# Rebalancing the context-projection quarters over the steps of the first half, with the stage-store, residual-staging and copy order moved to match

A Trainium2 kernel in raw Bass, reviewed for correctness before it was run.

## The reference

~~~python
import numpy as np
import jax
import jax.numpy as jnp
def _softmax(x, axis=-1):
    return jax.nn.softmax(x, axis=axis)
def _gelu(x):
    return jax.nn.gelu(x, approximate=True)
def _silu(x):
    return jax.nn.silu(x)
def _sigmoid(x):
    return jax.nn.sigmoid(x)
def _layernorm(x, axis=-1, eps=1e-05):
    m = jnp.mean(x, axis=axis, keepdims=True)
    v = jnp.var(x, axis=axis, keepdims=True)
    return (x - m) / jnp.sqrt(v + eps)
def _scatter_add(tgt, idx, src, axis=0):
    return tgt.at[idx].add(src)
def _segment_sum(src, seg, n):
    return jax.ops.segment_sum(src, seg, n)
kernel_name = 'mk_decoder_postln_d1_seqx_r2_06634d'
def setup_inputs(seed: int=0):
    np.random.seed(seed)
    _w = jnp.asarray
    def _rec_inputs():
        import jax
        import jax.numpy as jnp
        _rk = jax.random.key(seed)
        x = 2.818e-05 + 1 * jax.random.normal(jax.random.fold_in(_rk, 1), (8, 512, 512), jnp.float32)
        _lenS = 512 - jax.random.randint(jax.random.fold_in(_rk, 7), (8,), 0, max(1, 512 // 4) + 1, jnp.int32)
        _lenS2 = 512 - jax.random.randint(jax.random.fold_in(_rk, 8), (8,), 0, max(1, 512 // 4) + 1, jnp.int32)
        _ctx_2048P = jax.random.normal(jax.random.fold_in(_rk, 11), (8, 16, 1024), jnp.float32)
        _ctx_2048c = jax.random.dirichlet(jax.random.fold_in(_rk, 511), 0.3 * jnp.ones((16,), jnp.float32), (8, 512))
        _ctx_2048t = jnp.einsum('bsk,bkd->bsd', _ctx_2048c, _ctx_2048P)
        _ctx_2048t = _ctx_2048t * jax.lax.rsqrt(jnp.mean(jnp.square(_ctx_2048t)) + 1e-12) * 0.953939
        ctx_2048 = -0.000125008 + 0.999885 * (_ctx_2048t + 0.3 * jax.random.normal(jax.random.fold_in(_rk, 611), (8, 512, 1024), jnp.float32))
        _validS = jnp.arange(512)[None, :] < _lenS[:, None]
        _validS2 = jnp.arange(512)[None, :] < _lenS2[:, None]
        _causal = jnp.tril(jnp.ones((512, 512), dtype=bool))
        mask_BxS2_fk1 = jnp.where(jnp.broadcast_to(_validS2[:, :], (8, 512)), 1.0, 0.0).astype(jnp.float32)
        return (x, ctx_2048, mask_BxS2_fk1)
    x, ctx_2048, mask_BxS2_fk1 = _rec_inputs()
    def _L0_attn_setup():
        import jax, jax.numpy as jnp
        import numpy as np
        T, B, E, H = (512, 2, 512, 16)
        D = E // H
        R = 2 * T - 1
        def _rel_shift(x):
            b, h, q, r = x.shape
            zp = jnp.zeros((b, h, q, 1), x.dtype)
            xp = jnp.concatenate([zp, x], axis=3)
            xp = xp.reshape(b, h, r + 1, q)[:, :, 1:, :]
            return xp.reshape(b, h, q, r)
        key = jax.random.key(seed)
        ks = jax.random.split(key, 8)
        std = (2.0 / (E + E)) ** 0.5
        return {'x': jax.random.normal(ks[0], (T, B, E), jnp.float32), 'pos': jax.random.normal(ks[1], (R, 1, E), jnp.float32), 'in_proj_weight': jax.random.normal(ks[2], (3 * E, E), jnp.float32) * std, 'in_proj_bias': jnp.zeros((3 * E,), jnp.float32), 'pos_proj_weight': jax.random.normal(ks[3], (E, E), jnp.float32) * std, 'pos_proj_bias': jnp.zeros((E,), jnp.float32), 'out_proj_weight': jax.random.normal(ks[4], (E, E), jnp.float32) * std, 'out_proj_bias': jnp.zeros((E,), jnp.float32), 'r_w_bias': jax.random.normal(ks[5], (H, D), jnp.float32) * 0.02, 'r_r_bias': jax.random.normal(ks[6], (H, D), jnp.float32) * 0.02}
    _L0_attn_all = _L0_attn_setup()
    _L0_attn_in = {k: v for k, v in _L0_attn_all.items() if k in ('pos', 'in_proj_weight', 'in_proj_bias', 'pos_proj_weight', 'pos_proj_bias', 'out_proj_weight', 'out_proj_bias', 'r_w_bias', 'r_r_bias')}
    del _L0_attn_all
    def _L0_xattn_setup():
        import jax, jax.numpy as jnp
        import numpy as np
        B, S, T = (32, 256, 256)
        SRC_SIZE, TGT_SIZE, OUT_SIZE, NUM_HEAD = (1024, 512, 512, 8)
        HEAD_DIM = OUT_SIZE // NUM_HEAD
        key = jax.random.key(seed)
        ks = jax.random.split(key, 12)
        src = jax.random.normal(ks[0], (B, S, SRC_SIZE), dtype=jnp.float32)
        tgt = jax.random.normal(ks[1], (B, T, TGT_SIZE), dtype=jnp.float32)
        src_mask = (jax.random.uniform(ks[2], (B, S)) > 0.3).astype(jnp.float32)
        src_mask = src_mask.at[:, 0].set(1.0)
        tgt_mask = (jax.random.uniform(ks[3], (B, T)) > 0.3).astype(jnp.float32)
        tgt_mask = tgt_mask.at[:, 0].set(1.0)
        def lin(k, out_f, in_f):
            return jax.random.normal(k, (out_f, in_f), dtype=jnp.float32) / np.sqrt(in_f)
        W_src = lin(ks[4], 2 * OUT_SIZE, SRC_SIZE)
        b_src = jnp.zeros((2 * OUT_SIZE,), jnp.float32)
        W_tgt = lin(ks[5], OUT_SIZE, TGT_SIZE)
        b_tgt = jnp.zeros((OUT_SIZE,), jnp.float32)
        W_out = lin(ks[6], OUT_SIZE, OUT_SIZE + TGT_SIZE)
        b_out = jnp.zeros((OUT_SIZE,), jnp.float32)
        return {'src': src, 'tgt': tgt, 'src_mask': src_mask, 'tgt_mask': tgt_mask, 'W_src': W_src, 'b_src': b_src, 'W_tgt': W_tgt, 'b_tgt': b_tgt, 'W_out': W_out, 'b_out': b_out}
    _L0_xattn_all = _L0_xattn_setup()
    _L0_xattn_in = {k: v for k, v in _L0_xattn_all.items() if k in ('W_src', 'b_src', 'W_tgt', 'b_tgt', 'W_out', 'b_out')}
    del _L0_xattn_all
    def _L0_ffn_setup():
        import jax, jax.numpy as jnp
        import numpy as np
        EXP_W, MAN_W = (4, 3)
        EXP_MAC, MAN_MAC = (5, 10)
        B, S, D = (8, 1024, 512)
        H = 4 * D
        def float_quantize(x, exp, man):
            bias = 2 ** (exp - 1) - 1
            min_exp = 1 - bias
            max_val = (2.0 - 2.0 ** (-man)) * 2.0 ** bias
            ax = jnp.abs(x)
            e = jnp.floor(jnp.log2(jnp.where(ax > 0, ax, 1.0)))
            e = jnp.maximum(e, float(min_exp))
            scale = jnp.exp2(e - man)
            q = jnp.round(x / scale) * scale
            q = jnp.where(jnp.abs(q) > max_val, jnp.sign(x) * jnp.inf, q)
            return jnp.where(ax == 0, x, q)
        key = jax.random.key(seed)
        k = jax.random.split(key, 5)
        return {'x': jax.random.normal(k[0], (B, S, D), dtype=jnp.float32), 'w1': jax.random.normal(k[1], (H, D), dtype=jnp.float32) * 0.02, 'b1': jax.random.normal(k[2], (H,), dtype=jnp.float32) * 0.02, 'w2': jax.random.normal(k[3], (D, H), dtype=jnp.float32) * 0.02, 'b2': jax.random.normal(k[4], (D,), dtype=jnp.float32) * 0.02}
    _L0_ffn_all = _L0_ffn_setup()
    _L0_ffn_in = {k: v for k, v in _L0_ffn_all.items() if k in ('w1', 'b1', 'w2', 'b2')}
    del _L0_ffn_all
    return {'x': x, 'ctx_2048': ctx_2048, 'mask_BxS2_fk1': mask_BxS2_fk1, 'L0_attn_pos': _L0_attn_in['pos'], 'L0_attn_in_proj_weight': _L0_attn_in['in_proj_weight'], 'L0_attn_in_proj_bias': _L0_attn_in['in_proj_bias'], 'L0_attn_pos_proj_weight': _L0_attn_in['pos_proj_weight'], 'L0_attn_pos_proj_bias': _L0_attn_in['pos_proj_bias'], 'L0_attn_out_proj_weight': _L0_attn_in['out_proj_weight'], 'L0_attn_out_proj_bias': _L0_attn_in['out_proj_bias'], 'L0_attn_r_w_bias': _L0_attn_in['r_w_bias'], 'L0_attn_r_r_bias': _L0_attn_in['r_r_bias'], 'L0_xattn_W_src': _L0_xattn_in['W_src'], 'L0_xattn_b_src': _L0_xattn_in['b_src'], 'L0_xattn_W_tgt': _L0_xattn_in['W_tgt'], 'L0_xattn_b_tgt': _L0_xattn_in['b_tgt'], 'L0_xattn_W_out': _L0_xattn_in['W_out'], 'L0_xattn_b_out': _L0_xattn_in['b_out'], 'L0_ffn_w1': _L0_ffn_in['w1'], 'L0_ffn_b1': _L0_ffn_in['b1'], 'L0_ffn_w2': _L0_ffn_in['w2'], 'L0_ffn_b2': _L0_ffn_in['b2']}
def reference(x, ctx_2048, mask_BxS2_fk1, L0_attn_pos, L0_attn_in_proj_weight, L0_attn_in_proj_bias, L0_attn_pos_proj_weight, L0_attn_pos_proj_bias, L0_attn_out_proj_weight, L0_attn_out_proj_bias, L0_attn_r_w_bias, L0_attn_r_r_bias, L0_xattn_W_src, L0_xattn_b_src, L0_xattn_W_tgt, L0_xattn_b_tgt, L0_xattn_W_out, L0_xattn_b_out, L0_ffn_w1, L0_ffn_b1, L0_ffn_w2, L0_ffn_b2):
    import jax
    import jax.numpy as jnp
    def _L0_attn_ref(x, pos, in_proj_weight, in_proj_bias, pos_proj_weight, pos_proj_bias, out_proj_weight, out_proj_bias, r_w_bias, r_r_bias):
        import jax, jax.numpy as jnp
        import numpy as np
        T, B, E, H = (512, 2, 512, 16)
        D = E // H
        R = 2 * T - 1
        def _rel_shift(x):
            b, h, q, r = x.shape
            zp = jnp.zeros((b, h, q, 1), x.dtype)
            xp = jnp.concatenate([zp, x], axis=3)
            xp = xp.reshape(b, h, r + 1, q)[:, :, 1:, :]
            return xp.reshape(b, h, q, r)
        t, b, e = x.shape
        h, d = r_w_bias.shape
        qkv = x @ in_proj_weight.T + in_proj_bias
        q, k, v = jnp.split(qkv, 3, axis=-1)
        q = q.reshape(t, b, h, d)
        k = k.reshape(t, b, h, d)
        v = v.reshape(t, b, h, d)
        p = (pos @ pos_proj_weight.T + pos_proj_bias).reshape(-1, h, d)
        scale = 1.0 / jnp.sqrt(jnp.asarray(d, x.dtype))
        ac = jnp.einsum('tbhd,sbhd->bhts', q + r_w_bias, k)
        bd = jnp.einsum('tbhd,rhd->bhtr', q + r_r_bias, p)
        bd = _rel_shift(bd)[..., :t]
        attn = jax.nn.softmax((ac + bd) * scale, axis=-1)
        ctx = jnp.einsum('bhts,sbhd->tbhd', attn, v).reshape(t, b, e)
        return ctx @ out_proj_weight.T + out_proj_bias
    def _L0_xattn_ref(src, tgt, src_mask, tgt_mask, W_src, b_src, W_tgt, b_tgt, W_out, b_out):
        import jax, jax.numpy as jnp
        import numpy as np
        B, S, T = (32, 256, 256)
        SRC_SIZE, TGT_SIZE, OUT_SIZE, NUM_HEAD = (1024, 512, 512, 8)
        HEAD_DIM = OUT_SIZE // NUM_HEAD
        b, s, _ = src.shape
        t = tgt.shape[1]
        src_trans = jnp.einsum('bsf,of->bso', src, W_src) + b_src
        tgt_trans = jnp.einsum('btf,of->bto', tgt, W_tgt) + b_tgt
        src_trans = src_trans * src_mask[:, :, None]
        tgt_trans = tgt_trans * tgt_mask[:, :, None]
        src_key, src_val = jnp.split(src_trans, 2, axis=2)
        k = src_key.reshape(b, s, NUM_HEAD, HEAD_DIM)
        v = src_val.reshape(b, s, NUM_HEAD, HEAD_DIM)
        q = tgt_trans.reshape(b, t, NUM_HEAD, HEAD_DIM)
        scores = jnp.einsum('bthd,bshd->bhts', q, k) / np.sqrt(HEAD_DIM)
        scores = jnp.where(src_mask[:, None, None, :] == 0, -jnp.inf, scores)
        attn = jax.nn.softmax(scores, axis=-1)
        tgt_update = jnp.einsum('bhts,bshd->bthd', attn, v).reshape(b, t, OUT_SIZE)
        cat_tgt = jnp.concatenate([tgt, tgt_update], axis=2)
        return jnp.einsum('btf,of->bto', cat_tgt, W_out) + b_out
    def _L0_ffn_ref(x, w1, b1, w2, b2):
        import jax, jax.numpy as jnp
        import numpy as np
        EXP_W, MAN_W = (4, 3)
        EXP_MAC, MAN_MAC = (5, 10)
        B, S, D = (8, 1024, 512)
        H = 4 * D
        def float_quantize(x, exp, man):
            bias = 2 ** (exp - 1) - 1
            min_exp = 1 - bias
            max_val = (2.0 - 2.0 ** (-man)) * 2.0 ** bias
            ax = jnp.abs(x)
            e = jnp.floor(jnp.log2(jnp.where(ax > 0, ax, 1.0)))
            e = jnp.maximum(e, float(min_exp))
            scale = jnp.exp2(e - man)
            q = jnp.round(x / scale) * scale
            q = jnp.where(jnp.abs(q) > max_val, jnp.sign(x) * jnp.inf, q)
            return jnp.where(ax == 0, x, q)
        h = jax.nn.relu(jnp.einsum('bsd,hd->bsh', x, w1) + b1)
        hq = float_quantize(h, EXP_W, MAN_W)
        wq = float_quantize(w2, EXP_W, MAN_W)
        bq = float_quantize(b2, EXP_MAC, MAN_MAC)
        out = jnp.einsum('bsh,dh->bsd', hq, wq) + bq
        out = float_quantize(out, EXP_MAC, MAN_MAC)
        return out
    x = _layernorm(x + _L0_attn_ref(x, L0_attn_pos, L0_attn_in_proj_weight, L0_attn_in_proj_bias, L0_attn_pos_proj_weight, L0_attn_pos_proj_bias, L0_attn_out_proj_weight, L0_attn_out_proj_bias, L0_attn_r_w_bias, L0_attn_r_r_bias), axis=-1)
    x = _layernorm(x + _L0_xattn_ref(ctx_2048, x, mask_BxS2_fk1, mask_BxS2_fk1, L0_xattn_W_src, L0_xattn_b_src, L0_xattn_W_tgt, L0_xattn_b_tgt, L0_xattn_W_out, L0_xattn_b_out), axis=-1)
    x = _layernorm(x + _L0_ffn_ref(x, L0_ffn_w1, L0_ffn_b1, L0_ffn_w2, L0_ffn_b2), axis=-1)
    return x
_drawn_inputs = setup_inputs
def setup_inputs(seed=0):
    import zlib
    import numpy as np
    out = dict(_drawn_inputs(seed))
    spreads = {'L0_attn_in_proj_bias': (0.0, 0.1),
     'L0_attn_pos_proj_bias': (0.0, 0.8),
     'L0_attn_out_proj_bias': (0.0, 0.1),
     'L0_xattn_b_src': (0.0, 0.1),
     'L0_xattn_b_tgt': (0.0, 0.689),
     'L0_xattn_b_out': (0.0, 0.1)}
    factors = {'L0_attn_r_w_bias': 7.683,
     'L0_attn_r_r_bias': 7.813,
     'L0_ffn_b1': 3.902,
     'L0_ffn_b2': 3.021}
    for name, (base, spread) in spreads.items():
        noise = np.random.default_rng([zlib.crc32(name.encode()), seed]).standard_normal(out[name].shape)
        drawn = base * np.exp(spread * noise) if base else spread * noise
        out[name] = jnp.asarray(drawn.astype(out[name].dtype))
    for name, factor in factors.items():
        out[name] = (out[name] * factor).astype(out[name].dtype)
    return out
~~~

## The kernel before

This version passed the check below.

Parts that the change does not touch are left out, as marked.

~~~python
from contextlib import ExitStack
import concourse.bass as bass
from concourse import mybir
F32 = mybir.dt.float32
F16 = mybir.dt.float16
F8 = mybir.dt.float8e4
ALU = mybir.AluOpType
ACT = mybir.ActivationFunctionType
AX = mybir.AxisListType
P = 128
E = 512
KT = E // P
T = 8
B = 512
NB = B // P
H1, D1 = 16, 32
R = 16
C = 1024
CT = C // P
NBATCH = 8
H2, D2 = 8, 64
DV = D2 + 1
FF = 2048
FT = FF // P
WS = 64.0
EPS = 1e-5
NEG = -1e30
BQ, BO, BS, BG = 0, 3 * E, 4 * E, 4 * E + 2 * E
NROW = BG + H1 * R
def terms(a, b):
    return ((a[0], b[0]), (a[0], b[1]), (a[1], b[0]))
class Sems:
    def __init__(self, nc, ctx):
        self.nc, self.ctx = nc, ctx
    def __call__(self, name):
        return self.ctx.enter_context(self.nc.semaphore(name))
# ... lines 37 to 66 left out
def prepare_a(nc, ctx, d, w):
    sb = lambda name, shape, dt: ctx.enter_context(nc.sbuf_tensor(name, shape, dt))
# ... lines 69 to 79 left out
    trb = [ctx.enter_context(nc.psum_tensor(f"pa_tr{i}", [P, 512], F32)) for i in range(4)]
    posb = ctx.enter_context(nc.psum_tensor("pa_pos", [P, 512], F32))
    gb = [ctx.enter_context(nc.psum_tensor(f"pa_g{i}", [P, 512], F32)) for i in range(2)]
    g0b = ctx.enter_context(nc.psum_tensor("pa_gbias", [P, 512], F32))
# ... lines 84 to 93 left out
    POS_AT, G_AT = 12, 18
# ... lines 95 to 168 left out
                for o in range(4):
                    mm = pe.matmul(g0b[0:2, o * 64:(o + 1) * 64], bqr2[:, o, :],
                                   pb[:, o, :, :].rearrange("p h r -> p (h r)"), start=True, stop=True)
                mm.then_inc(g_filled, 1)
            pe.wait_ge(made, 2)
            seen = set()
            for n, (name, src, _, lo) in enumerate(jobs):
                if n == POS_AT:
                    projected_positions()
                if n == G_AT:
                    position_weights()
                if name not in seen:
                    pe.wait_ge(loaded[name], 16)
                    seen.add(name)
                if n >= 4:
                    pe.wait_ge(tr_lo, n - 3)
                for k in range(4):
                    mm = pe.transpose(trb[n % 4][:, k * P:(k + 1) * P], src[:, k * P:(k + 1) * P], w.ident[:, :])
                mm.then_inc(tr_filled, 1)
        @block.vector
        def _(dve):
            def biases_and_projected_positions():
                dve.wait_ge(loaded["small"], 16 * 12)
                dve.wait_ge(zeroed, 2)
                for q in range(2):
                    dve.tensor_tensor(bqr2[:, :, q], bcols[:, 1, :], bcols[:, 2, :], ALU.add).then_inc(step, 1)
                dve.tensor_tensor(raw[:, 0:E], raw[:, 0:E], rww[:, :], ALU.add).then_inc(step, 1)
                dve.wait_ge(pos_filled, 2)
                for q in range(4):
                    rows = slice(32 * q, 32 * q + 32)
                    dve.tensor_tensor(pb[rows, :, q, :], posb[rows, 256:256 + 4 * R].rearrange("p (o r) -> p o r", o=4),
                                      bcols[rows, 0, :].unsqueeze(2).to_broadcast([32, 4, R]),
                                      ALU.add).then_inc(pb_ready, 1)
                dve.wait_ge(step, 3)
                dve.sem_inc(pb_ready, 1)
            def position_weights():
                dve.wait_ge(g_filled, 3)
                dve.tensor_scalar(raw[:, BG:NROW], g0b[0:2, 0:256], WS, None, ALU.mult).then_inc(step, 1)
                for n in range(2):
                    dve.wait_ge(g_hi, n + 1)
                    dve.scalar_tensor_tensor(
                        out=w.gT[1][:, 2 * n:2 * n + 2, :, :].rearrange("p k h r -> p (k h r)"), in0=gb[n][:, :],
                        scalar=WS, in1=w.gT[0][:, 2 * n:2 * n + 2, :, :].rearrange("p k h r -> p (k h r)"),
                        op0=ALU.mult, op1=ALU.subtract).then_inc(g_lo, 1)
                dve.wait_ge(step, 6)
                negated_high_rows(dve, w.rows[0:2, BG:NROW], raw[:, BG:NROW], step)
                dve.wait_ge(step, 7)
                split_rows(dve, w.rows[0:2, BG:NROW], raw[:, BG:NROW], w.ident, step)
            for n, (name, _, hi, lo) in enumerate(jobs):
                if n == POS_AT:
                    biases_and_projected_positions()
                if n == POS_AT + 3:
                    dve.wait_ge(scaled, 1)
                    dve.wait_ge(zeroed, 3)
                    negated_high_rows(dve, w.rows[0:2, 0:BG], raw[:, 0:BG], step)
                if n == POS_AT + 5:
                    dve.wait_ge(step, 4)
                    split_rows(dve, w.rows[0:2, 0:BG], raw[:, 0:BG], w.ident, step)
                if n == G_AT:
                    position_weights()
                dve.wait_ge(tr_hi, n + 1)
                src = trb[n % 4][:, :].rearrange("p (k o) -> p k o", k=4)
                if lo is None:
                    dve.sem_inc(tr_lo, 1)
                else:
                    dve.scalar_tensor_tensor(out=lo, in0=src, scalar=WS, in1=hi, op0=ALU.mult,
                                             op1=ALU.subtract).then_inc(tr_lo, 1)
RING = 3
QUARTERS = 8 * NBATCH
class FirstHalf:
    STEPS = 16 * NB + 4
    SCORES_FIRST = (0, 0, 1, 1, 1, 1, 1, 1)
    SCORES = (1, 1, 2, 1, 2, 1, 2, 1)
    VALUES = (0, 1, 0, 1, 0, 1, 0, 1)
    VALUES_LAST = (1, 2, 1, 2, 2, 1, 2, 2)
    def __init__(self):
        counts = []
        for b in range(NB):
            counts += self.SCORES if b else self.SCORES_FIRST
            counts += self.VALUES if b < NB - 1 else self.VALUES_LAST
        at, self.by_step = 0, []
        for n in counts:
            self.by_step.append(list(range(at, at + n)))
            at += n
        assert at == QUARTERS, at
        self.first_uses = [("x", t) for t in range(T)] + [("c", n) for n in range(5)]
        order = list(self.first_uses)
        for g in range(self.STEPS):
            order += self.uses(g)
        self.use_no = {use: u for u, use in enumerate(order)}
        order = [("k", t) for t in range(T)] + [("q", 0)]
        for g in range(self.STEPS):
            order += self.projections(g)
        self.pj_no = {job: n for n, job in enumerate(order)}
    def quarters(self, g):
        return self.by_step[g] if 0 <= g < 16 * NB else []
    def tiles(self, g):
        return [8 * (g // 16) + g % 8] if 0 <= g < 16 * NB and g % 16 >= 8 else []
    def uses(self, g):
        b, t = g // 16, g % 8
        out = [("o", n) for n in self.tiles(g - 1)]
        if b < NB - 1 and (1 <= g % 16 <= 8):
            out.append(("x", 8 * (b + 1) + g % 16 - 1))
        return out + [("c", n + 5) for n in self.quarters(g) if n + 5 < QUARTERS]
    def turns(self, g):
        late = [use for use in self.uses(g - 1) if use[0] == "c"] if g else [("c", 4)]
        return late + [use for use in self.uses(g) if use[0] != "c"]
    def loads_after(self, g):
        return [use for use in self.uses(g + 1) if use[0] != "o"]
    def projections(self, g):
        b, t = g // 16, g % 8
        if g >= 16 * NB:
            return []
        if g % 16 < 8:
            out = [("v", 8 * b + t)]
            if b == 0:
                out += [("q", t + 1)] if t + 1 < T else []
                out.append(("p", t))
            return out
        return [(kind, 8 * (b + 1) + t) for kind in "qkp"] if b < NB - 1 else []
def phase_a(nc, ctx, d, w):
    sb = lambda name, shape, dt: ctx.enter_context(nc.sbuf_tensor(name, shape, dt))
    sem = Sems(nc, ctx)
    pair = lambda name, shape: [sb(f"{name}_{x}", shape, F16) for x in ("hi", "lo")]
    q, k = w.q, w.k
    v, prod = w.v, w.prod
    bd = sb("bd", [P, T, H1, T], F32)
    pr = sb("pr", [P, T, H1, T], F32)
    xT = pair("xT", [P, T, KT, P])
    xn, xn_ld = w.xn, w.xn_ld
    cn = [sb(f"cn{i}", [P, 512], F32) for i in range(2)]
    cT = [pair(f"cT{i}", [P, CT, 256]) for i in range(2)]
    rows16 = [pair(f"rows16_{i}", [P, 512]) for i in range(RING)]
    stage = [pair(f"stage{i}", [P, 512]) for i in range(2)]
    ctx1 = sb("ctx1", [P, E], F32)
    mx = ctx1[:, 0:T * H1]
    c1T = pair("c1T", [P, KT, P])
    x1 = [sb(f"x1_{i}", [P, E], F32) for i in range(3)]
    small = sb("small", [P, 42], F32)
    stats = [small[:, 6 * i:6 * i + 6] for i in range(3)]
    mv = [small[:, 18 + 2 * i:20 + 2 * i] for i in range(3)]
    rstd = [small[:, 24 + 3 * i:27 + 3 * i] for i in range(3)]
    mk = [small[:, 33 + 2 * i:35 + 2 * i] for i in range(2)]
    mks = [small[:, 37 + 2 * i:39 + 2 * i] for i in range(2)]
    vs = small[:, 41:42]
    bank = lambda name: ctx.enter_context(nc.psum_tensor(name, [P, 512], F32))
    pj_b = [bank(f"pj_b{i}") for i in range(3)]
# ... lines 316 to 335 left out
        o, kk = n // 2, n % 2
        hi, lo = (z[:, 4 * kk:4 * kk + 4, o * P:(o + 1) * P] for z in w.wsT)
        return w.ws_n[o][:, kk * 512:(kk + 1) * 512], sm_b[n % 3], hi, lo
    def row_source(kind, i):
        return {"x": xn[i % 2], "c": cn[i % 2], "o": ctx1}[kind][:, :]
    def turned_into(kind, i, z):
        if kind == "x":
            return xT[z][:, i % T, :, :]
        if kind == "o":
            return c1T[z][:, :, :]
        return cT[(i // 4) % 2][z][:, 4 * (i % 2):4 * (i % 2) + 4, (i % 4) // 2 * P:((i % 4) // 2 + 1) * P]
    def wait_turned(pe, kind, i):
        u = plan.use_no[kind, i]
        pe.wait_ge(turned[u % RING], 32 * (u // RING + 1))
    with nc.Block() as block:
        @block.sync
        def _(sp):
            def load_rows(kind, i):
                if i >= 2:
                    sp.wait_ge(s["row_lo"], plan.use_no[kind, i - 2] + 1)
                if kind == "x":
                    sp.dma_start(xn[i % 2][:, :], x_in[i // T, i % T]).then_inc(xn_ld[i % 2], 16)
                else:
                    b, off = i // 8, i % 8
                    sp.dma_start(cn[i % 2][:, :], ctx_q[b, off // 4, (off % 4) // 2, :, off % 2, :]).then_inc(
                        cn_ld[i % 2], 16)
            def turn(kind, i):
                u = plan.use_no[kind, i]
                sp.wait_ge(s["row_lo"], u + 1)
                if kind == "x" and i >= T:
                    sp.wait_ge(s["pj_filled"], plan.pj_no["v", i - T] + 1)
                if kind == "o" and i:
                    sp.wait_ge(s["om_filled"], i)
                if kind == "c" and i >= 8:
                    sp.wait_ge(s["sm_filled"], 4 * (i // 4 - 1))
                for z in range(2):
                    sp.dma_start_transpose(turned_into(kind, i, z), rows16[u % RING][z][:, :]).then_inc(
                        turned[u % RING], 16)
            def load_mask(j):
                if j >= 2:
                    sp.wait_ge(s["mk_scaled"], j - 1)
                with nc.allow_non_contiguous_dma(reason="a mask as a column"):
                    sp.dma_start(mk[j % 2][:, :], m_in[j // 2, j % 2]).then_inc(mk_ld[j % 2], 16)
            def store_stage(n):
                sp.wait_ge(s["sm_lo"], n + 1)
                batch, hs, c = n // 8, (n % 8) // 4, n % 4
                for z in range(2):
                    if c < 2:
                        dst = kt_out[batch, z, :, 2 * c:2 * c + 2, hs * 256:(hs + 1) * 256]
                        src = stage[n % 2][z][:, :].rearrange("p (o s) -> p o s", o=2)
                    else:
                        dst = v_out[batch, z, 2 * hs + c - 2]
                        src = stage[n % 2][z][:, :]
                    sp.dma_start(dst, src).then_inc(st_out[n % 2], 16)
            def load_residual(n):
                if n >= 3:
                    sp.wait_ge(x1_out[n % 3], 16 * (n // 3))
                sp.dma_start(x1[n % 3][:, :], x_in[n // T, n % T]).then_inc(res_ld[n % 3], 16)
            def store_x1(n):
                sp.wait_ge(s["ln_done"], n + 1)
                sp.dma_start(x1_o[n // T, n % T], x1[n % 3][:, :]).then_inc(x1_out[n % 3], 16)
            load_mask(0)
            for i in range(2):
                load_rows("c", i)
            for kind, i in plan.first_uses:
                if kind == "x" or i < 4:
                    turn(kind, i)
                if (kind, i + 2) in plan.first_uses and (kind, i + 2) not in (("x", 0), ("x", 1)):
                    load_rows(kind, i + 2)
            for use in plan.loads_after(-1):
                load_rows(*use)
            for g in range(plan.STEPS):
                for n in plan.quarters(g - 1):
                    store_stage(n)
                for n in plan.tiles(g - 4):
                    store_x1(n)
                for use in plan.turns(g):
                    turn(*use)
                for use in plan.loads_after(g):
                    load_rows(*use)
                for n in plan.quarters(g):
                    if n % 4 == 2 and n + 2 < QUARTERS:
                        load_mask((n + 2) // 4)
                for n in plan.tiles(g - 1):
                    load_residual(n)
                if g == 16 * (NB - 1) + 8 and w.b_ld is not None:
                    sp.wait_ge(s["sc_done"], 8 * NB)
                    sp.dma_start(w.wt_n, d.tgt_w.rearrange("(o p) k -> p o k", p=P)).then_inc(w.b_ld["wt"], 16)
                    sp.dma_start(w.wx_n, d.xout_w.rearrange("(o p) k -> p o k", p=P)).then_inc(w.b_ld["wx"], 16)
                if g == 16 * (NB - 1) + 13 and w.b_ld is not None:
                    for n in range(0, NB * T, T):
                        sp.wait_ge(x1_out[n % 3], 16 * (n // 3 + 1))
                    sp.dma_start(w.x1n, w.x1_d.rearrange("b (tt p) e -> b p tt e", p=P)[0]).then_inc(w.x_ld, 16)
            if w.b_ld is None:
                all_stored(sp, w)
        @block.gpsimd
        def _(pool):
            def scale_mask(j):
                if j >= 2:
                    pool.wait_ge(s["sm_lo"], 4 * (j - 1))
                pool.wait_ge(mk_ld[j % 2], 16 * (j // 2 + 1))
                pool.tensor_tensor(mks[j % 2][:, :], mk[j % 2][:, :], w.consts[:, 3:5],
                                   ALU.mult).then_inc(s["mk_scaled"], 1)
            def row_lo(kind, i):
                u = plan.use_no[kind, i]
                hi, lo = rows16[u % RING]
                pool.wait_ge(s["row_hi"], u + 1)
                pool.tensor_tensor(lo[:, :], row_source(kind, i), hi[:, :], ALU.subtract).then_inc(s["row_lo"], 1)
            def norm_factors(n):
                pool.wait_ge(s["ln_mv"], n + 1)
                layer_norm_factors(pool, w, mv[n % 3], vs, rstd[n % 3], s["ln_rstd"], 4 * n)
            for use in plan.first_uses:
                row_lo(*use)
            scale_mask(0)
            for g in range(plan.STEPS):
                for n in plan.tiles(g - 3):
                    norm_factors(n)
                for use in plan.uses(g):
                    row_lo(*use)
                for n in plan.quarters(g):
                    if n % 4 == 2 and n + 2 < QUARTERS:
                        scale_mask((n + 2) // 4)
        @block.tensor
        def _(pe):
            def weight_transposes(n):
                src, bank, _, _ = ws_job(n)
                pe.wait_ge(w.ws_ld[n // 4], 32)
                if n >= 3:
                    pe.wait_ge(ws_lo, n - 2)
                for j in range(4):
                    mm = pe.transpose(bank[:, j * P:(j + 1) * P], src[:, j * P:(j + 1) * P], w.ident[:, :])
                mm.then_inc(ws_filled, 1)
            def projection(kind, i):
                t, n = i % T, plan.pj_no[kind, i]
                if kind == "p":
                    rel = slice(T - 1 - t, 2 * T - 1 - t)
                    rhs = [z[:, :, :, rel] for z in w.gT]
                    bias = w.rows[:, BG:NROW].rearrange("p (h r) -> p h r", h=H1)[:, :, rel]
                    out = pj_b[n % 3][:, 0:P].rearrange("p (h r) -> p h r", h=H1)
                else:
                    a = "qkv".index(kind)
                    rhs = [z[:, :, a * E:(a + 1) * E] for z in w.winT]
                    bias, out = w.rows[:, a * E:(a + 1) * E], pj_b[n % 3][:, :]
                wait_turned(pe, "x", i)
                if n >= 3:
                    pe.wait_ge(s["pj_copied"], n - 2)
                for j in range(KT):
                    for m, (a, c) in enumerate(terms([z[:, t, j, :] for z in xT], [z[:, j] for z in rhs])):
                        pe.matmul(out, a, c, start=(j == 0 and m == 0), stop=False)
                pe.matmul(out, w.ones[:, 0:P], bias, start=False, stop=True).then_inc(s["pj_filled"], 1)
            def output_projection(n):
# ... lines 487 to 517 left out
                    mm = pe.matmul(out[:, :], w.ones[:, 0:P], w.rows[:, BS + E:BS + 2 * E], start=False, stop=True)
                mm.then_inc(s["sm_filled"], 1)
            for t in range(T):
                weight_transposes(2 * t)
                weight_transposes(2 * t + 1)
                projection("k", t)
            projection("q", 0)
            pe.wait_ge(ws_lo, 16)
            for g in range(plan.STEPS):
                for n in plan.tiles(g - 2):
                    output_projection(n)
                for n in plan.quarters(g):
                    context_products(n)
                for kind, i in plan.projections(g):
                    projection(kind, i)
        @block.scalar
        def _(act):
            def row_hi(kind, i):
                u = plan.use_no[kind, i]
                if u >= RING:
                    act.wait_ge(turned[u % RING], 32 * (u // RING))
                if kind == "x":
                    act.wait_ge(xn_ld[i % 2], 16 * (i // 2 + 1))
                elif kind == "c":
                    act.wait_ge(cn_ld[i % 2], 16 * (i // 2 + 1))
                else:
                    act.wait_ge(s["av_done"], i + 1)
                act.activation(rows16[u % RING][0][:, :], row_source(kind, i), ACT.Copy).then_inc(s["row_hi"], 1)
            def copy_projection(kind, i):
                b, t, n = i // T, i % T, plan.pj_no[kind, i]
                if b:
                    if kind in "qk":
                        act.wait_ge(s["sc_done"], 8 * b)
                    elif kind == "p":
                        act.wait_ge(s["probs"], 6 * (b - 1) + 1)
                    else:
                        act.wait_ge(s["av_prod"], 8 * b)
                act.wait_ge(s["pj_filled"], n + 1)
                dst = {"q": q, "k": k, "v": v, "p": bd}[kind]
                src = pj_b[n % 3]
                src = src[:, 0:P].rearrange("p (h r) -> p h r", h=H1) if kind == "p" else src[:, :]
                act.activation(dst[:, t], src, ACT.Copy, scale=1.0 / WS).then_inc(s["pj_copied"], 1)
            def stage_hi(n):
                act.wait_ge(s["sm_filled"], n + 1)
                if n >= 2:
                    act.wait_ge(st_out[n % 2], 32 * (n // 2))
                scale = 1.0 / WS
                if n % 4 >= 2:
                    act.wait_ge(s["mk_scaled"], n // 4 + 1)
                    scale = mks[(n // 4) % 2][:, n % 4 - 2:n % 4 - 1]
                act.activation(stage[n % 2][0][:, :], sm_b[n % 3][:, :], ACT.Copy, scale=scale).then_inc(s["sm_hi"], 1)
            def normalize(n):
                act.wait_ge(s["ln_rstd"], 4 * n + 4)
                f = rstd[n % 3]
                act.activation(x1[n % 3][:, :], x1[n % 3][:, :], ACT.Identity, bias=f[:, 1:2],
                               scale=f[:, 0:1]).then_inc(s["ln_done"], 1)
            def exponentials(b):
                act.wait_ge(s["probs"], 6 * b + 3)
                act.activation(pr[:, :, :, :], pr[:, :, :, :], ACT.Exp, scale=D1 ** -0.5).then_inc(s["exped"], 1)
            def weights_hi(n):
                _, bank, hi, _ = ws_job(n)
                act.wait_ge(ws_filled, n + 1)
                act.activation(hi, bank4(bank), ACT.Copy, scale=WS).then_inc(ws_hi, 1)
            firsts = list(plan.first_uses)
            for use in firsts[:3]:
                row_hi(*use)
            for t in range(T):
                weights_hi(2 * t)
                weights_hi(2 * t + 1)
                for use in firsts[3 + t:4 + t]:
                    row_hi(*use)
                copy_projection("k", t)
            for use in firsts[3 + T:]:
                row_hi(*use)
            copy_projection("q", 0)
            for g in range(plan.STEPS):
                for use in plan.uses(g):
                    row_hi(*use)
                if g % 16 == 8 and g < 16 * NB:
                    exponentials(g // 16)
                for n in plan.quarters(g):
                    stage_hi(n)
                for kind, i in plan.projections(g):
                    copy_projection(kind, i)
                for n in plan.tiles(g - 3):
                    normalize(n)
        @block.vector
        def _(dve):
            def stage_lo(n):
                scale = mks[(n // 4) % 2][:, n % 4 - 2:n % 4 - 1] if n % 4 >= 2 else 1.0 / WS
                hi, lo = stage[n % 2]
                dve.wait_ge(s["sm_hi"], n + 1)
                dve.scalar_tensor_tensor(out=lo[:, :], in0=sm_b[n % 3][:, :], scalar=scale, in1=hi[:, :],
                                         op0=ALU.mult, op1=ALU.subtract).then_inc(s["sm_lo"], 1)
            def score_products(b, t):
                if t == 0:
                    dve.wait_ge(s["pj_copied"], max(plan.pj_no["k", 8 * b + i] for i in range(T)) + 1)
                    if b:
                        dve.wait_ge(s["av_done"], 8 * b)
                else:
                    dve.wait_ge(s["sc_done"], 8 * b + t)
                dve.wait_ge(s["pj_copied"], plan.pj_no["q", 8 * b + t] + 1)
                dve.tensor_tensor(prod[:, :, :], q[:, t, :].unsqueeze(1).to_broadcast([P, T, E]), k[:, :, :],
                                  ALU.mult).then_inc(s["sc_prod"], 1)
            def score_sums(b, t):
                dve.wait_ge(s["sc_prod"], 8 * b + t + 1)
                dve.tensor_reduce(pr[:, t].rearrange("p h s -> p s h"),
                                  prod[:, :, :].rearrange("p s (h d) -> p s h d", h=H1), AX.X,
                                  ALU.add).then_inc(s["sc_done"], 1)
            def softmax(b):
                flat = pr[:, :, :, :].rearrange("p t h s -> p (t h) s")
                wide = mx.unsqueeze(2).to_broadcast([P, T * H1, T])
                n = 6 * b
                dve.wait_ge(s["sc_done"], 8 * b + 8)
                dve.wait_ge(s["pj_copied"], max(plan.pj_no["p", 8 * b + i] for i in range(T)) + 1)
                dve.tensor_tensor(flat, flat, bd[:, :, :, :].rearrange("p t h s -> p (t h) s"),
                                  ALU.add).then_inc(s["probs"], 1)
                dve.wait_ge(s["probs"], n + 1)
                if b:
                    dve.wait_ge(s["row_lo"], plan.use_no["o", 8 * b - 1] + 1)
                dve.tensor_reduce(mx, flat, AX.X, ALU.max).then_inc(s["probs"], 1)
                dve.wait_ge(s["probs"], n + 2)
                dve.tensor_tensor(flat, flat, wide, ALU.subtract).then_inc(s["probs"], 1)
                dve.wait_ge(s["exped"], b + 1)
                dve.tensor_reduce(mx, flat, AX.X, ALU.add).then_inc(s["probs"], 1)
                dve.wait_ge(s["probs"], n + 4)
                dve.reciprocal(mx, mx).then_inc(s["probs"], 1)
                dve.wait_ge(s["probs"], n + 5)
                dve.tensor_tensor(flat, flat, wide, ALU.mult).then_inc(s["probs"], 1)
            def context_products(b, t):
                if t == 0:
                    dve.wait_ge(s["probs"], 6 * b + 6)
                    dve.wait_ge(s["pj_copied"], max(plan.pj_no["v", 8 * b + i] for i in range(T)) + 1)
                else:
                    dve.wait_ge(s["av_done"], 8 * b + t)
                by_head = lambda z: z[:, :, :].rearrange("p s (h d) -> p s h d", h=H1)
                probs = pr[:, t].rearrange("p h s -> p s h").unsqueeze(3).to_broadcast([P, T, H1, D1])
                dve.tensor_tensor(by_head(prod), probs, by_head(v), ALU.mult).then_inc(s["av_prod"], 1)
            def context_sums(b, t):
                n = 8 * b + t
                dve.wait_ge(s["av_prod"], n + 1)
                dve.tensor_tensor(prod[:, 0:4, :], prod[:, 0:4, :], prod[:, 4:8, :], ALU.add).then_inc(s["av_half"], 1)
                dve.wait_ge(s["av_half"], 2 * n + 1)
                dve.tensor_tensor(prod[:, 0:2, :], prod[:, 0:2, :], prod[:, 2:4, :], ALU.add).then_inc(s["av_half"], 1)
                if n:
                    dve.wait_ge(s["row_lo"], plan.use_no["o", n - 1] + 1)
                dve.wait_ge(s["av_half"], 2 * n + 2)
                dve.tensor_tensor(ctx1[:, :], prod[:, 0, :], prod[:, 1, :], ALU.add).then_inc(s["av_done"], 1)
            def residual_and_moments(n):
                i = n % 3
                dve.wait_ge(s["om_filled"], n + 1)
                dve.wait_ge(res_ld[i], 16 * (n // 3 + 1))
                dve.scalar_tensor_tensor(out=x1[i][:, :], in0=om_b[n % 2][:, :], scalar=1.0 / WS, in1=x1[i][:, :],
                                         op0=ALU.mult, op1=ALU.add).then_inc(s["om_used"], 1)
                dve.wait_ge(s["om_used"], n + 1)
                dve.bn_stats(stats[i][:, :], x1[i][:, :]).then_inc(s["ln_stats"], 1)
                dve.wait_ge(s["ln_stats"], n + 1)
                dve.bn_aggr(mv[i][:, :], stats[i][:, :]).then_inc(s["ln_mv"], 1)
            for n in range(16):
                _, bank, hi, lo = ws_job(n)
                dve.wait_ge(ws_hi, n + 1)
                dve.scalar_tensor_tensor(out=lo, in0=bank4(bank), scalar=WS, in1=hi, op0=ALU.mult,
                                         op1=ALU.subtract).then_inc(ws_lo, 1)
            for g in range(plan.STEPS):
                b, t = g // 16, g % 8
                if g < 16 * NB and g % 16 < 8:
                    score_products(b, t)
                    score_sums(b, t)
                    for n in plan.tiles(g - 2):
                        residual_and_moments(n)
                elif g < 16 * NB:
                    if t == 0:
                        softmax(b)
                    context_products(b, t)
                    for n in plan.tiles(g - 2):
                        residual_and_moments(n)
                    context_sums(b, t)
                else:
                    for n in plan.tiles(g - 2):
                        residual_and_moments(n)
                for n in plan.quarters(g):
                    stage_lo(n)
def phase_b(nc, ctx, d, w):
    sb = lambda name, shape, dt: ctx.enter_context(nc.sbuf_tensor(name, shape, dt))
    sem = Sems(nc, ctx)
    pair = lambda name, shape: [sb(f"{name}_{x}", shape, F16) for x in ("hi", "lo")]
    wtT, wxT, w1T = pair("wtT", [P, KT, E]), pair("wxT", [P, 2 * KT, E]), pair("w1T", [P, KT, FF])
    w2T = sb("w2T", [P, FT, E], F8)
    rows_b = sb("rows_b", [P, E], F16)
    b2q = sb("b2q", [P, E], F16)
    b1, bt = sb("b1", [P, FT], F32), sb("bt", [P, 4], F32)
    ident16 = sb("ident16", [P, P], F16)
    x1n, x2 = w.x1n, w.q[:, 4:8, :]
    o, pf = w.k[:, 0:4, :], w.k[:, 4:8, :]
    x1T = pair("x1T", [P, KT, B])
    qf = [sb(f"qf{i}", [P, B], F32) for i in range(2)]
    qn = pair("qn", [P, 4, B])
    q1 = sb("q1", [P, H2, B], F16)
    q2 = sb("q2", [P, H2, B], F16)
    k2 = sb("k2", [P, H2, B], F16)
    k1 = sb("k1", [P, H2, B], F16)
    v_hi, v_lo = sb("v_hi", [P, 4, H2, DV], F16), sb("v_lo", [P, 4, E], F16)
    mz = sb("mz", [P, 8, DV], F16)
    mrow = sb("mrow", [P, B], F32)
    mneg = sb("mneg", [P, B], F32)
    mcol = sb("mcol", [P, 4], F32)
    mbias = sb("mbias", [P, 4], F32)
    junk = sb("junk", [P, B], F16)
    mx = sb("mxb", [P, 2, 4], F32)
    ph = pair("p", [P, 4, B])
    rden = sb("rden", [P, 2, 4], F32)
    oT = pair("oT", [P, KT, B])
    x2T = pair("x2T", [P, KT, B])
    hq = sb("hq", [P, FT, B], F8)
    w1_n = [z[:, 2 * i:2 * i + 2, :].rearrange("p a b -> p (a b)").bitcast(F32) for z in x2T for i in range(2)]
    w2_n = [hq[:, 4 * i:4 * i + 4, :].rearrange("p a b -> p (a b)").bitcast(F32) for i in range(4)]
    raw, b2_n = [oT[i][0:(2, P)[i], 0:2, :].rearrange("p a b -> p (a b)").bitcast(F32) for i in range(2)]
    f16o = [sb(f"f16o{i}", [P, E], F16) for i in range(2)]
    stats = [sb(f"statsb{i}", [P, 6], F32) for i in range(4)]
    mv = [sb(f"mvb{i}", [P, 2], F32) for i in range(8)]
    rstd = [sb(f"rstdb{i}", [P, 3], F32) for i in range(8)]
    vs = sb("vsb", [P, 1], F32)
    bank = lambda name: ctx.enter_context(nc.psum_tensor(name, [P, 512], F32))
    st_b = [bank(f"b_st{i}") for i in range(2)]
    sx_b = [bank(f"b_sx{i}") for i in range(2)]
    ff_b = [bank(f"b_ff{i}") for i in range(2)]
    av_b, mr_b = bank("b_av"), bank("b_mr")
    tq_b, om_b = [*st_b, mr_b, av_b], [*sx_b, *ff_b]
    names = ("xt_filled", "xt_hi", "xt_lo", "q_filled", "q_masked", "q_hi", "q_lo", "m_made", "sx_filled", "sx_max",
             "negm", "mr_filled", "mr_copied", "st_filled", "st_exp", "p_hi", "p_lo", "av_filled", "o_rden",
             "o_norm", "ot_filled", "ot_hi", "ot_lo", "om_filled", "om_used", "x2t_filled", "x2t_hi", "x2t_lo",
             "f1_filled", "relu", "f2_filled", "f2_used", "f2_sum", "l2_stats", "l2_mv", "l2_rstd", "l2_done",
             "l3_stats", "l3_mv", "l3_rstd", "l3_done", "m_ld", "k_ld", "v_ld",
             "rows_ld", "cols_ld", "made", "rows_made", "step", "wq_filled", "wq_hi", "wq_lo", "w1_filled", "w1_hi", "w1_lo",
             "w2_filled", "w2_done")
    s = {n: sem("B_" + n) for n in names}
    GROUPS = ((0, 1), (1, 2), (2, 4))
    qs_ld = [[sem(f"B_qs_ld{i}{a}") for a in range(2)] for i in range(len(GROUPS))]
    xr_ld = [sem(f"B_xr_ld{i}") for i in range(4)]
    out_st = [sem(f"B_out_st{i}") for i in range(4)]
    w1_ld, w2_ld = ([sem(f"B_{n}_ld{i}") for i in range(4)] for n in ("w1", "w2"))
    alone = {e: sem(f"B_alone_{e}") for e in ("sp", "dve", "pe", "act")}
    x1_in = w.x1_d.rearrange("b (tt p) e -> b p tt e", p=P)
    k_in = w.kT_d.rearrange("b z (h d) s -> b z d h s", h=H2)
    v_in = w.v_d.rearrange("b z (st p) o -> b z p st o", p=P)
    m_col = d.mask.rearrange("b (st p) -> b p st", p=P)
    out_o = d.out.rearrange("b (tt p) e -> b tt p e", p=P)
    col = lambda z, i: z[:, :, i * P:(i + 1) * P]
    bank4 = lambda z: z[:, :].rearrange("p (j c) -> p j c", j=4)
    jobs = [(w.wt_n[:, o_, :], col(wtT[0], o_), col(wtT[1], o_)) for o_ in range(4)]
    jobs += [(w.wx_n[:, o_, k * 512:(k + 1) * 512], col(wxT[0][:, 4 * k:4 * k + 4, :], o_),
              col(wxT[1][:, 4 * k:4 * k + 4, :], o_)) for o_ in range(4) for k in range(2)]
    w2_dst = lambda n: col(w2T[:, 4 * (n % 4):4 * (n % 4) + 4, :], n // 4)
    with nc.Block() as block:
# ... lines 772 to 1305 left out
def decoder_layer(nc, d, stop_after=None):
    w = Names()
    w.x1_d = nc.dram_tensor("x1_scratch", [T, B, E], F32).ap() if stop_after is None else d.x1_d
    w.kT_d = nc.dram_tensor("kT_scratch", [NBATCH, 2, E, B], F16).ap() if stop_after is None else d.kT_d
    w.v_d = nc.dram_tensor("v_scratch", [NBATCH, 2, B, E], F16).ap() if stop_after is None else d.v_d
    with ExitStack() as both:
        keep = lambda ctx, name, shape, dt: ctx.enter_context(nc.sbuf_tensor(name, shape, dt))
# ... lines 1313 to 1345 left out
_INS = {"x": "x", "ctx": "ctx_2048", "mask": "mask_BxS2_fk1", "pos": "L0_attn_pos", "in_w": "L0_attn_in_proj_weight",
# ... lines 1347 to 1351 left out
def kernel(**inputs):
# ... lines 1353 to 1358 left out
    for short, name in _INS.items():
        a = _np.ascontiguousarray(inputs[name])
        arrays[f"in_{short}_dram"] = a
        d.__dict__[short] = (nc.dram_tensor(f"in_{short}_dram", a.shape, _mybir.dt.from_np(a.dtype),
                                            kind="ExternalInput").ap())
    d.out = nc.dram_tensor("out_0_dram", (T, B, E), F32, kind="ExternalOutput").ap()
# ... lines 1365 to 1367 left out
~~~

## The change

The 64 context-projection quarters are redistributed over the attention steps, so that more of them fall where TensorE and ScalarE have slack and fewer where VectorE is on the critical path. VectorE now computes the low half of a staged quarter one step later, behind a large product or inside the softmax while the exponentials run, so it need not stall on ScalarE's high half. The sync queue issues row transposes before the staged stores, and the first query projection is copied out ahead of the last initial row splits.

~~~diff
--- before.py
+++ after.py
@@ -237,11 +237,11 @@
 QUARTERS = 8 * NBATCH
 class FirstHalf:
     STEPS = 16 * NB + 4
     SCORES_FIRST = (0, 0, 1, 1, 1, 1, 1, 1)
-    SCORES = (1, 1, 2, 1, 2, 1, 2, 1)
-    VALUES = (0, 1, 0, 1, 0, 1, 0, 1)
-    VALUES_LAST = (1, 2, 1, 2, 2, 1, 2, 2)
+    SCORES = (2, 1, 1, 2, 1, 1, 2, 1)
+    VALUES = (2, 1, 1, 0, 0, 0, 0, 0)
+    VALUES_LAST = (3, 2, 2, 1, 2, 1, 1, 1)
     def __init__(self):
         counts = []
         for b in range(NB):
             counts += self.SCORES if b else self.SCORES_FIRST
@@ -404,14 +404,14 @@
                     load_rows(kind, i + 2)
             for use in plan.loads_after(-1):
                 load_rows(*use)
             for g in range(plan.STEPS):
-                for n in plan.quarters(g - 1):
-                    store_stage(n)
                 for n in plan.tiles(g - 4):
                     store_x1(n)
                 for use in plan.turns(g):
                     turn(*use)
+                for n in plan.quarters(g - 1):
+                    store_stage(n)
                 for use in plan.loads_after(g):
                     load_rows(*use)
                 for n in plan.quarters(g):
                     if n % 4 == 2 and n + 2 < QUARTERS:
@@ -586,11 +586,11 @@
                 weights_hi(2 * t + 1)
                 for use in firsts[3 + t:4 + t]:
                     row_hi(*use)
                 copy_projection("k", t)
+            copy_projection("q", 0)
             for use in firsts[3 + T:]:
                 row_hi(*use)
-            copy_projection("q", 0)
             for g in range(plan.STEPS):
                 for use in plan.uses(g):
                     row_hi(*use)
                 if g % 16 == 8 and g < 16 * NB:
@@ -637,8 +637,10 @@
                     dve.wait_ge(s["row_lo"], plan.use_no["o", 8 * b - 1] + 1)
                 dve.tensor_reduce(mx, flat, AX.X, ALU.max).then_inc(s["probs"], 1)
                 dve.wait_ge(s["probs"], n + 2)
                 dve.tensor_tensor(flat, flat, wide, ALU.subtract).then_inc(s["probs"], 1)
+                for n in plan.quarters(16 * b + 7):
+                    stage_lo(n)
                 dve.wait_ge(s["exped"], b + 1)
                 dve.tensor_reduce(mx, flat, AX.X, ALU.add).then_inc(s["probs"], 1)
                 dve.wait_ge(s["probs"], n + 4)
                 dve.reciprocal(mx, mx).then_inc(s["probs"], 1)
@@ -681,23 +683,28 @@
             for g in range(plan.STEPS):
                 b, t = g // 16, g % 8
                 if g < 16 * NB and g % 16 < 8:
                     score_products(b, t)
+                    for n in plan.quarters(g - 1):
+                        stage_lo(n)
                     score_sums(b, t)
                     for n in plan.tiles(g - 2):
                         residual_and_moments(n)
                 elif g < 16 * NB:
                     if t == 0:
                         softmax(b)
                     context_products(b, t)
+                    if t:
+                        for n in plan.quarters(g - 1):
+                            stage_lo(n)
                     for n in plan.tiles(g - 2):
                         residual_and_moments(n)
                     context_sums(b, t)
                 else:
+                    for n in plan.quarters(g - 1):
+                        stage_lo(n)
                     for n in plan.tiles(g - 2):
                         residual_and_moments(n)
-                for n in plan.quarters(g):
-                    stage_lo(n)
 def phase_b(nc, ctx, d, w):
     sb = lambda name, shape, dt: ctx.enter_context(nc.sbuf_tensor(name, shape, dt))
     sem = Sems(nc, ctx)
     pair = lambda name, shape: [sb(f"{name}_{x}", shape, F16) for x in ("hi", "lo")]
~~~

## The check

The check is the build for the chip, then a run in the instruction-level simulator with its race detector on. The run must end, and the outputs must be finite and agree with the reference within bounds. The ways it can end:

A. it passes
B. a data race: two accesses to the same memory (SBUF, PSUM or DRAM) that nothing orders, a PSUM bank conflict among them
C. a semaphore race: a wait that different increments can meet, or an increment or clear that is not ordered with a wait and can change what the wait sees
D. deadlock or hang: instructions wait on each other for ever, whether the build finds the cycle, the simulator stops, or the run times out
E. NaN or inf turns up in an output or on the way
F. wrong values: finite, but they differ from the reference by more than the check allows
G. a read of memory that was never written or still holds another tile's data, or an access out of bounds
H. the build refuses the kernel: no space, an operand or instruction that the hardware rules do not allow, or a check of the builder such as low-precision accumulation
I. the chip stops the program with an error

## The review, before the run

**Schedule.** The new tables sum to 6+4, 11+4, 11+4 and 11+13, which is 64, so the assertion on `QUARTERS` holds. The steps that matter are:
- g54: quarters 48, 49
- g55: quarter 50
- g56: quarters 51, 52, 53
- g57: quarters 54, 55

Step 56 is the first ever to carry three quarters, since the old tables never exceeded two. The surrounding double buffers include `cn`, `stage`, `mk` and `mks`.

**Checked and found safe**
- `stage_lo` coverage: each step handles `quarters(g - 1)`. Quarter 16b+7's work moves into `softmax`, `if t:` avoids repeating it (here 16b+7 is the step, as in `quarters(16 * b + 7)`), and the tail at g=64 takes quarter 63. Each quarter runs once, in order.
- `stage_lo(n)` waits `sm_hi` n+1, so ScalarE has left that bank.
- `mks` reuse waits `sm_lo >= 4 * (j - 1)`, which covers both readers of the old mask.
- `turns(g)` still follows `use_no` order, so the `turned` counts stay at 32 per use.
- First quarter of each half batch: the last context tile it needs is always used at least one step earlier (c55 at g55 for quarter 52, c63 at g59 for quarter 60).
- `copy_projection("q", 0)` moved up: `pj_copied` order is unchanged, and the PE needs neither c3 nor c4 for it.
- Two-quarter steps: `stage_hi` of a and a+1 needs stores from earlier steps. SP issues these by step g, after turns whose `row_hi` ScalarE has already run.
- Shapes, dtypes and arithmetic are untouched.

**Least trustworthy: step 56 and its loads**

SP at step 55 runs `loads_after(55)`, which is c56, c57, c58. `load_rows("c", 58)` executes `sp.wait_ge(s["row_lo"], plan.use_no[kind, i - 2] + 1)`, so it waits for `row_lo` of c56. That use belongs to step 56, the same step as c58. With at most two context tiles per step, tile i-2 always belonged to an earlier step.

GpSimd reaches `row_lo("c", 56)` only after finishing step 55. There quarter 50 satisfies `n % 4 == 2`, so it calls `scale_mask(13)`. That waits `mk_ld[1] >= 16 * (13 // 2 + 1)` = 112. Loads 1, 3, 5, 7, 9 and 11 give 96, and the seventh is `load_mask(13)`.

SP issues `load_mask(13)` in step 55, in the loop after `loads_after(55)`. The cycle is therefore:
1. SP `load_rows("c", 58)` waits for Pool `row_lo("c", 56)`.
2. Pool is held at `scale_mask(13)`, waiting for `load_mask(13)`.
3. `load_mask(13)` is behind `load_rows("c", 58)` in SP's own order.

No other engine increments `mk_ld[1]` or `row_lo`, so nothing breaks it.

**A second cycle in the same step**

If the mask loads were moved ahead, ScalarE in step 56 would still run `stage_hi(53)`, which waits `st_out[1] >= 32 * 26` = 832. The odd stores 1 to 51 number 26, so it needs `store_stage(51)`.

That store is in SP step 57, now after `turn(*use)`. `turns(57)` ends with `("o", 24)`, because tile 24 is produced in step 56. The turn waits for `row_lo`, which waits for `row_hi("o", 24)`. ScalarE runs that in step 57, behind the blocked `stage_hi(53)`. With only two stage buffers, a third quarter in one step needs a store from the following SP step.

**Earlier steps.** Steps 8, 16, 19, 22, 24, 32, 35, 38, 40, 48, 51 and 54 have two quarters. There the second load waits on a tile from a previous step, which GpSimd handles before any later mask scaling. The rings have at most three uses per step, and the oldest is turned first. No race shows up before step 55, so the stall should be the first failure.

Chances: A 2%, B 1%, C 1%, D 94%, E 0%, F 1%, G 0%, H 1%, I 0%.
Forecast: D.

## The result

The version deadlocked.

~~~text
DeadlockException: Deadlock detected!
simulate(): machine quiescent with 55 timeline(s) still parked — deadlock:
  core 0 I-1487: parked on SemWait { wait: SyncWait { sync_type: semaphore, id: 133, ant_name: Some("A_row_hi"), wait_mode: sem_ge_imm, wait_value: Some(30), wait_reg: None }, receive_overhead_ns: 35 }
  core 0 I-1489: parked on DeviceAcquire { device: Engine { engine: Pool, component: WAIT_STAGE }, role: OTHER, parts: DeviceParts { mask: 65535, mode: 0 } }
  core 0 I-1491: parked on DeviceAcquire { device: Engine { engine: Pool, component: WAIT_STAGE }, role: OTHER, parts: DeviceParts { mask: 65535, mode: 0 } }
  core 0 I-1493: parked on DeviceAcquire { device: Engine { engine: Pool, component: WAIT_STAGE }, role: OTHER, parts: DeviceParts { mask: 65535, mode: 0 } }
  core 0 I-1495: parked on DeviceAcquire { device: Engine { engine: Pool, component: WAIT_STAGE }, role: OTHER, parts: DeviceParts { mask: 65535, mode: 0 } }
  core 0 I-1497: parked on DeviceAcquire { device: Engine { engine: Pool, component: WAIT_STAGE }, role: OTHER, parts: DeviceParts { mask: 65535, mode: 0 } }
  core 0 I-1499: parked on DeviceAcquire { device: Engine { engine: Pool, component: WAIT_STAGE }, role: OTHER, parts: DeviceParts { mask: 65535, mode: 0 } }
  core 0 I-1501: parked on DeviceAcquire { device: Engine { engine: Pool, component: WAIT_STAGE }, role: OTHER, parts: DeviceParts { mask: 65535, mode: 0 } }
  core 0 I-1503: parked on DeviceAcquire { device: Engine { engine: Pool, component: WAIT_STAGE }, role: OTHER, parts: DeviceParts { mask: 65535, mode: 0 } }
  core 0 I-1511: parked on DeviceAcquire { device: Engine { engine: Pool, component: ISSUE_QUEUE }, role: OTHER, parts: DeviceParts { mask: 65535, mode: 0 } }
  core 0 I-3011: parked on DeviceAcquire { device: Engine { engine: PE, component: WAIT_STAGE }, role: OTHER, parts: DeviceParts { mask: 65535, mode: 0 } }
  core 0 I-3011: parked on SemWait { wait: SyncWait { sync_type: semaphore, id: 156, ant_name: Some("A_turned2"), wait_mode: sem_ge_imm, wait_value: Some(320), wait_reg: None }, receive_overhead_ns: 29 }
  core 0 I-3012: parked on DeviceAcquire { device: Engine { engine: PE, component: WAIT_STAGE }, role: OTHER, parts: DeviceParts { mask: 65535, mode: 0 } }
  core 0 I-3013: parked on DeviceAcquire { device: Engine { engine: PE, component: WAIT_STAGE }, role: OTHER, parts: DeviceParts { mask: 65535, mode: 0 } }
  core 0 I-3014: parked on DeviceAcquire { device: Engine { engine: PE, component: WAIT_STAGE }, role: OTHER, parts:
~~~

## The repair

A later version passed the same check. Against the failing version:

~~~diff
--- before.py
+++ after.py
@@ -234,19 +234,19 @@
                     dve.scalar_tensor_tensor(out=lo, in0=src, scalar=WS, in1=hi, op0=ALU.mult,
                                              op1=ALU.subtract).then_inc(tr_lo, 1)
 RING = 3
 QUARTERS = 8 * NBATCH
 class FirstHalf:
     STEPS = 16 * NB + 4
     SCORES_FIRST = (0, 0, 1, 1, 1, 1, 1, 1)
     SCORES = (2, 1, 1, 2, 1, 1, 2, 1)
     VALUES = (2, 1, 1, 0, 0, 0, 0, 0)
-    VALUES_LAST = (3, 2, 2, 1, 2, 1, 1, 1)
+    VALUES_LAST = (2, 2, 2, 2, 2, 1, 1, 1)
     def __init__(self):
         counts = []
         for b in range(NB):
             counts += self.SCORES if b else self.SCORES_FIRST
             counts += self.VALUES if b < NB - 1 else self.VALUES_LAST
         at, self.by_step = 0, []
         for n in counts:
             self.by_step.append(list(range(at, at + n)))
             at += n
@@ -402,21 +402,25 @@
                     turn(kind, i)
                 if (kind, i + 2) in plan.first_uses and (kind, i + 2) not in (("x", 0), ("x", 1)):
                     load_rows(kind, i + 2)
             for use in plan.loads_after(-1):
                 load_rows(*use)
             for g in range(plan.STEPS):
                 for n in plan.tiles(g - 4):
                     store_x1(n)
                 for use in plan.turns(g):
-                    turn(*use)
+                    if use[0] == "c":
+                        turn(*use)
                 for n in plan.quarters(g - 1):
                     store_stage(n)
+                for use in plan.turns(g):
+                    if use[0] != "c":
+                        turn(*use)
                 for use in plan.loads_after(g):
                     load_rows(*use)
                 for n in plan.quarters(g):
                     if n % 4 == 2 and n + 2 < QUARTERS:
                         load_mask((n + 2) // 4)
                 for n in plan.tiles(g - 1):
                     load_residual(n)
                 if g == 16 * (NB - 1) + 8 and w.b_ld is not None:
                     sp.wait_ge(s["sc_done"], 8 * NB)
@@ -632,20 +636,20 @@
                 dve.wait_ge(s["pj_copied"], max(plan.pj_no["p", 8 * b + i] for i in range(T)) + 1)
                 dve.tensor_tensor(flat, flat, bd[:, :, :, :].rearrange("p t h s -> p (t h) s"),
                                   ALU.add).then_inc(s["probs"], 1)
                 dve.wait_ge(s["probs"], n + 1)
                 if b:
                     dve.wait_ge(s["row_lo"], plan.use_no["o", 8 * b - 1] + 1)
                 dve.tensor_reduce(mx, flat, AX.X, ALU.max).then_inc(s["probs"], 1)
                 dve.wait_ge(s["probs"], n + 2)
                 dve.tensor_tensor(flat, flat, wide, ALU.subtract).then_inc(s["probs"], 1)
-                for n in plan.quarters(16 * b + 7):
-                    stage_lo(n)
+                for part in plan.quarters(16 * b + 7):
+                    stage_lo(part)
                 dve.wait_ge(s["exped"], b + 1)
                 dve.tensor_reduce(mx, flat, AX.X, ALU.add).then_inc(s["probs"], 1)
                 dve.wait_ge(s["probs"], n + 4)
                 dve.reciprocal(mx, mx).then_inc(s["probs"], 1)
                 dve.wait_ge(s["probs"], n + 5)
                 dve.tensor_tensor(flat, flat, wide, ALU.mult).then_inc(s["probs"], 1)
             def context_products(b, t):
                 if t == 0:
                     dve.wait_ge(s["probs"], 6 * b + 6)
~~~

## Which parts matter

Each of these was run through the same check:

- only the part of the repair at lines 243 to 243 (from `VALUES_LAST = (3, 2, 2, 1, 2, 1, 1, 1)`) of the failing version: deadlocked, as before
- only the part of the repair at lines 411 to 414 (from `turn(*use)`) of the failing version: deadlocked, as before
- only the part of the repair at lines 641 to 642 (from `for n in plan.quarters(16 * b + 7):`) of the failing version: deadlocked, as before
- the repair without its part at lines 243 to 243 (from `VALUES_LAST = (3, 2, 2, 1, 2, 1, 1, 1)`) of the failing version: deadlocked, as before
- the repair without its part at lines 411 to 414 (from `turn(*use)`) of the failing version: passed the check
- the repair without its part at lines 641 to 642 (from `for n in plan.quarters(16 * b + 7):`) of the failing version: deadlocked, as before

## Why

**First fault: a loop variable that overwrites a semaphore base.** `softmax(b)` sets `n = 6 * b` and uses it for every later `probs` threshold. The change inserts `for n in plan.quarters(16 * b + 7):` between the subtract and the sum. After that loop, `n` is a quarter number.

For b = 0 the first eight counts are `SCORES_FIRST`, which sum to 6, so step 7 holds quarter 5. VectorE's order in `softmax(0)` is then:

1. Add, max and subtract raise `probs` to 3.
2. The loop runs `stage_lo(5)` and leaves n = 5.
3. The wait `dve.wait_ge(s["exped"], b + 1)` can be met, since `exponentials(0)` needs `probs` at 3.
4. The sum raises `probs` to 4.
5. `dve.wait_ge(s["probs"], n + 4)` now asks for 9 instead of 4.

In the printed code only `softmax` increments `probs`, and its next increment comes after this wait. VectorE therefore waits on itself for ever. Later batches would ask for 24, 39 and 54 where 10, 16 and 22 are reached.

**How this matches the message.** Uses 0 to 12 are `first_uses`, steps 1 to 7 take 13 to 25, and step 8 takes 26 to 28 (x15, c11, c12). Use 29 is `("o", 0)` at step 9.

- Pool is parked on `A_row_hi` at 30, which is `row_lo("o", 0)`.
- PE is parked on `A_turned2` at 320. Since 29 = 3·9 + 2, only use 29 gives that ring and value.
- ScalarE's `row_hi("o", 0)` needs `av_done` at 1. That comes from `context_sums(0, 0)`, which VectorE's code places after `softmax(0)`.

VectorE's own entry is not in the printed text, so its place is inferred from these numbers.

**Second fault, behind the first: three quarters in one step.** `VALUES_LAST = (3, ...)` gives step 56 the quarters 51, 52 and 53.

- In SP's step 55, `load_rows("c", 58)` precedes `load_mask(13)`. It waits for `row_lo` of c56.
- In Pool's step 55, `scale_mask(13)` precedes step 56's `row_lo("c", 56)`. It waits for that mask load.

There is a further cycle through `stage_hi(53)`, `store_stage(51)` and the turn of `("o", 24)`. The printed message shows neither cycle, because the run stopped long before them.

**The repair.**

- Renaming the loop variable to `part` restores the thresholds. Without it the rest deadlocked, and alone it also deadlocked.
- Changing `VALUES_LAST` to begin with 2 removes the triple. Without it the rest deadlocked, and alone it also deadlocked.
- Splitting the turns around `store_stage` is not needed. The repair without it passed, so the other two suffice together. It does not replace the new table either. It moves the stores ahead of the `"o"` turns, which would break the `store_stage(51)` cycle, but it leaves the `load_rows` cycle untouched.

Both needed lines are cures: one asks for values the program reaches, the other removes the circular order.

**Not settled.** The partial runs that deadlocked say only "deadlocked, as before". Of the two step-56 cycles, the code leaves the `load_rows` one to stop the version with the rename, the split turns and the old table, but no printed message shows it.

## On a chip

Yes: VectorE would wait for a `probs` value that nothing produces, so the kernel would hang on the chip too. This rests on the code and on the Trainium skill's "Debugging Trainium Hangs", which names unsatisfiable semaphore waits as a usual cause of a hang and describes the execute ending in a timeout.

## The review in hindsight

The letter was right, but the review named the second fault as the first failure. Its step-56 analysis holds by the code, and the run of the repair without the new table deadlocked, which supports its first cycle; by the code, the split turns in that run break the second.

The miss is in the list of safe items: "Quarter 16b+7's work moves into `softmax`, `if t:` avoids repeating it". This checked which quarters run and in what order. It assumed the inserted loop left the rest of `softmax` unchanged. Two lines above the insertion and three lines below it, `dve.wait_ge(s["probs"], n + 2)` and `dve.wait_ge(s["probs"], n + 4)` use the same name as the loop. Putting b = 0 and quarter 5 into the latter gives 9 against 4 increments.

The closing claim, "No race shows up before step 55, so the stall should be the first failure", was therefore wrong about which stall comes first. VectorE stops in step 8. The section on earlier steps examined loads, mask scaling and the ring turns, but did not re-evaluate the `probs` waits after the new loop.

## What to carry to other kernels

When a loop is inserted into a function that builds semaphore thresholds from a local variable, check whether the loop rebinds that name, then recompute every later wait for the first trip. When a step is given more items than any step had before, retrace each wait that reaches back a fixed number of items, because the item waited for may now lie in the same step. Finding one deadlock does not end the search: here two independent faults each kept the kernel deadlocked, and only removing both let it pass.
